# A change to a kernel

A Trainium2 kernel in Tile for eight cores. Each change is traced through the code before it is run; then its result is given, and at the end why.

## The inputs

From the reference program:

~~~python
kernel_name = 'mk_vit_tower_d1_tok_img1024_r4_64fd41'
~~~

The reference program's inputs, by name, type and shape, before any split over the cores:

~~~text
x: bfloat16 [4, 5, 128, 128]
L0_tok_W: bfloat16 [320, 256]
L0_tok_gamma: bfloat16 [256]
L0_attn_ln_w: bfloat16 [256]
L0_attn_ln_b: bfloat16 [256]
L0_attn_W_qkv: bfloat16 [256, 768]
L0_attn_b_qkv: bfloat16 [768]
L0_attn_W_proj: bfloat16 [256, 256]
L0_attn_b_proj: bfloat16 [256]
L0_ffn_router_w: bfloat16 [256, 8]
L0_ffn_w_in: bfloat16 [8, 256, 256]
L0_ffn_b_in: bfloat16 [8, 256]
L0_ffn_w_out: bfloat16 [8, 256, 256]
L0_ffn_b_out: bfloat16 [8, 256]
~~~

## The kernel

This version passes the check below.

~~~python
from concourse import bass, mybir
from concourse.replica_groups import get_cc_xor_peer_info
F32 = mybir.dt.float32
BF = mybir.dt.bfloat16
FP = mybir.dt.float16
ALU = mybir.AluOpType
ACTF = mybir.ActivationFunctionType
AX = mybir.AxisListType
ET = mybir.EngineType
EPS = 1e-5
SHIFT = 40.0
N = 256
def input_shard_spec():
    return {"x": (("core_a", "core_b"), None, None, None)}
def kernel(tc, ins, outs):
    nc = tc.nc
    V, S, G, T = nc.vector, nc.scalar, nc.gpsimd, nc.tensor
    out = outs[0]
    with (
        tc.sbuf_pool(name="sb", bufs=1) as sb,
        tc.psum_pool(name="pm", bufs=3) as pm,
    ):
        parts = [(0, 4), (4, 6), (6, 8)]
        got = [sb.tile([128, b - a, 256], BF, name="got%d" % a) for a, b in parts]
        mine = got[0][:, 0, :]
        lands = [got[0][:, 1:4, :], got[1][:], got[2][:]]
        with tc.manual_schedule():
            body(nc, tc, sb, pm, ins, mine, lands)
        with tc.collective(replica_groups=[list(range(8))], shared_outs=lands, sems=3) as cc:
            for arm in tc.SwitchCoreId([ET.Pool], n=128):
                r = arm.logical % 8
                if r:
                    to = get_cc_xor_peer_info(arm.logical, r)
                    i = next(i for i, (a, b) in enumerate(parts) if a <= r < b)
                    cc.remote_dma(got[i][:, r - parts[i][0], :], mine, remote_sem=cc.sems[i], pid=to.peer_pid, routing_id=to.peer_routing_id, dma_engine_mask=to.peer_dma_mask)
                else:
                    cc.wait_entry_barrier(synchronizes=[])
                    for i, (a, b) in enumerate(parts):
                        n = sum(get_cc_xor_peer_info(arm.logical + k, k).peer_dma_mask.bit_count() for k in range(max(a, 1), b))
                        cc.wait_inc(cc.sems[i], n, acquire=[lands[i]])
        for (a, b), t in zip(parts, got):
            nc.sync.dma_start(out=out[a // 2:b // 2].rearrange("b (p s) d -> p b (s d)", s=2), in_=t[:].rearrange("p (b s) d -> p b (s d)", s=2))
def body(nc, tc, sb, pm, ins, mine, blank):
    V, S, G, T = nc.vector, nc.scalar, nc.gpsimd, nc.tensor
    def pt(shape, dt=F32):
        return pm.tile(shape, dt, tag="m", name="pmt")
    def st(shape, dt, name):
        return sb.tile(shape, dt, name=name)
    S.preload_act_table_set("natural_log_exp_and_others")
    xt = st([40, 16, 128], BF, "xt")
    Wt = st([40, 8, 256], BF, "Wt")
    nc.sync.dma_start(out=Wt[:], in_=ins["L0_tok_W"][:, :].rearrange("(f q) d -> f q d", q=8))
    for c in range(5):
        (nc.sync if c < 4 else nc.gpsimd).dma_start(out=xt[8 * c:8 * c + 8], in_=ins["x"][0, c].rearrange("(h p) w -> p h w", p=8))
    gbc = st([128, 256], BF, "gbc")
    nc.sync.dma_start(out=gbc[:], in_=ins["L0_tok_gamma"][:].rearrange("(a b) -> a b", a=1).to_broadcast([128, 256]))
    cols = st([128, 6, 2], BF, "cols")
    def colload(i, ap, eng=nc.sync):
        with nc.allow_non_contiguous_dma("column"):
            eng.dma_start(out=cols[:, i, :], in_=ap.rearrange("(c p) -> p c", p=128))
    colload(0, ins["L0_tok_gamma"][:])
    colload(1, ins["L0_attn_ln_w"][:])
    wqkv = st([128, 2, 768], BF, "wqkv")
    nc.sync.dma_start(out=wqkv[:], in_=ins["L0_attn_W_qkv"][:, :].rearrange("(c p) n -> p c n", p=128))
    wp = st([128, 2, 256], BF, "wp")
    nc.sync.dma_start(out=wp[:], in_=ins["L0_attn_W_proj"][:, :].rearrange("(c p) n -> p c n", p=128))
    colload(2, ins["L0_attn_ln_b"][:])
    colload(3, ins["L0_attn_b_qkv"][0:256])
    colload(4, ins["L0_attn_b_qkv"][512:768])
    colload(5, ins["L0_attn_b_proj"][:])
    win = st([128, 8, 2, 256], BF, "win")
    wout = st([128, 8, 2, 256], BF, "wout")
    rw = st([128, 2, 8], BF, "rw")
    bin16 = st([128, 128], BF, "bin16")
    bout = st([8, 256], BF, "bout")
    nc.sync.dma_start(out=rw[:], in_=ins["L0_ffn_router_w"][:, :].rearrange("(c p) n -> p c n", p=128))
    for c in range(2):
        nc.sync.dma_start(out=win[:, :, c, :], in_=ins["L0_ffn_w_in"][:, c * 128:(c + 1) * 128, :].rearrange("e p n -> p e n"))
    for c in range(2):
        nc.sync.dma_start(out=wout[:, :, c, :], in_=ins["L0_ffn_w_out"][:, c * 128:(c + 1) * 128, :].rearrange("e p n -> p e n"))
    nc.sync.dma_start(out=bout[:], in_=ins["L0_ffn_b_out"][:, :])
    wz = st([128, 512], BF, "wz")
    V.memset(wz[:], 0.0)
    V.memset(bin16[:], 0.0)
    nc.sync.dma_start(out=bin16[0:16, :], in_=ins["L0_ffn_b_in"][:, :].rearrange("e (c n) -> (e c) n", n=128))
    idF = st([128, 128], FP, "idF")
    V.memset(idF[:], 0.0)
    Cm = st([128, 2, 257], FP, "Cm")
    V.memset(Cm[:, :, 0:256], -1.0 / N)
    V.memset(Cm[:, :, 256:257], 1.0 / N)
    mk = st([128, 2, 4], F32, "mk")
    V.memset(mk[:], 1.0)
    inv = st([128, 128], BF, "inv")
    V.memset(inv[:], 1.0 / N)
    inve = st([128, 128], BF, "inve")
    V.memset(inve[:], EPS * EPS / N)
    mh = st([128, 2], F32, "mh")
    V.memset(mh[:], -0.5)
    e3c = st([128, 1], F32, "e3c")
    V.memset(e3c[:], EPS ** 3)
    shc = st([128, 1], F32, "shc")
    V.memset(shc[:], -SHIFT)
    one1 = st([1, 1], F32, "one1")
    V.memset(one1[:], 1.0)
    va = st([128, 2, 16, 17], BF, "va")
    V.memset(va[:, :, :, 16:17], 1.0)
    pid = nc.partition_id(engines=[ET.DVE])
    own = pid % 2
    G.affine_select(out=idF[:], in_=idF[:], pattern=[[-1, 128]], compare_op=ALU.not_equal, fill=1.0, base=0, channel_multiplier=1)
    for c in range(2):
        blk = Cm[:, c, c * 128:(c + 1) * 128]
        G.affine_select(out=blk, in_=blk, pattern=[[-1, 128]], compare_op=ALU.not_equal, fill=255.0 / N, base=0, channel_multiplier=1)
    G.affine_select(out=mk[:], in_=mk[:], pattern=[[-16, 2], [-32, 4]], compare_op=ALU.is_ge, fill=0.0, base=0, channel_multiplier=1)
    G.affine_select(out=mk[:], in_=mk[:], pattern=[[16, 2], [32, 4]], compare_op=ALU.is_ge, fill=0.0, base=15, channel_multiplier=-1)
    ind = st([128, 16, 128], BF, "ind")
    G.tensor_copy(out=ind[:], in_=idF[:, 0:16].unsqueeze(2).to_broadcast([128, 16, 128]))
    for t in blank:
        G.memset(t, 0.0)
    mask = st([128, 2], F32, "mask")
    rwh = st([128, 2, 8], BF, "rwh")
    pwpool = tc.psum_pool(name="pw", bufs=1)
    pwp = pwpool.__enter__()
    pw = pwp.tile([128, 512], F32, tag="m", name="pw")
    def warm(n, cols=512):
        for _ in range(n):
            T.matmul(out=pw[:, 0:cols], lhsT=wz[:, 0:128], rhs=wz[:, 0:cols], start=True, stop=True)
    warm(8)
    colf = st([128, 6, 2], F32, "colf")
    gs = st([128, 2], F32, "gs")
    ct = st([128, 2], F32, "ct")
    CGC = st([128, 2, 257], FP, "CGC")
    V.tensor_reduce(out=gs[:, 0:1], in_=gbc[:], axis=AX.X, op=ALU.add)
    V.tensor_copy(out=colf[:, 0:2, :], in_=cols[:, 0:2, :])
    V.tensor_scalar(out=gs[:, 1:2], in0=gs[:, 0:1], scalar1=1.0 / (N * N), scalar2=None, op0=ALU.mult)
    V.tensor_scalar(out=ct[:], in0=colf[:, 0, :], scalar1=-1.0 / N, scalar2=gs[:, 1:2], op0=ALU.mult, op1=ALU.add)
    for c in range(2):
        V.tensor_scalar(out=CGC[:, c, 0:256], in0=gbc[:], scalar1=-1.0 / N, scalar2=ct[:, c:c + 1], op0=ALU.mult, op1=ALU.add)
        blk = CGC[:, c, c * 128:(c + 1) * 128]
        V.scalar_tensor_tensor(out=blk, in0=idF[:], scalar=colf[:, 0, c:c + 1], in1=blk, op0=ALU.mult, op1=ALU.add)
    V.tensor_scalar(out=CGC[:, :, 256:257], in0=ct[:].unsqueeze(2), scalar1=-1.0, scalar2=None, op0=ALU.mult)
    tb = st([128, 2, 2, 128], FP, "tb")
    tbf = tb[:].rearrange("p c a t -> p c (a t)")
    xv = xt[:].rearrange("f h w -> f (h w)").rearrange("f (t s q) -> f q s t", s=2, q=8)
    psA = tc.psum_pool(name="psA", bufs=4)
    pa = psA.__enter__()
    pT = [pt([128, 256]) for _ in range(2)]
    pu = [pa.tile([128, 512], F32, tag="s", name="pu") for _ in range(2)]
    pc = [pa.tile([128, 512], F32, tag="s", name="pc") for _ in range(2)]
    for d in range(2):
        for q in range(8):
            T.matmul(out=pT[d][:].rearrange("p (a t) -> p a t", a=2), lhsT=Wt[:, q, d * 128:(d + 1) * 128], rhs=xv[:, q], start=(q == 0), stop=(q == 7))
        S.copy(out=tbf[:, d], in_=pT[d][:])
    for k in range(2):
        for c in range(2):
            T.matmul(out=pu[c][:, 0:256], lhsT=CGC[:, k, c * 128:(c + 1) * 128], rhs=tbf[:, k], start=(k == 0), stop=(k == 1))
        for c in range(2):
            T.matmul(out=pc[c][:, 0:256], lhsT=Cm[:, k, c * 128:(c + 1) * 128], rhs=tbf[:, k], start=(k == 0), stop=(k == 1))
    ucl = st([128, 2, 256], FP, "ucl")
    sqU = st([128, 2, 256], BF, "sqU")
    sqT = st([128, 2, 256], BF, "sqT")
    uown = st([128, 2, 128], FP, "uown")
    town = st([128, 2, 128], FP, "town")
    sqo = st([128, 2, 2, 128], BF, "sqo")
    def own_copy(dst, src):
        V.tensor_copy(out=dst, in_=src[:, :, bass.ds(own * 128, 128)])
    def squ(c):
        S.activation(out=sqU[:, c], in_=pu[c][:, 0:256], func=ACTF.Square, scale=float((1 + EPS) ** 0.5))
    def sqt(c):
        S.activation(out=sqT[:, c], in_=pc[c][:, 0:256], func=ACTF.Square)
    def ucl_(c):
        V.tensor_scalar(out=ucl[:, c], in0=pu[c][:, 0:256], scalar1=colf[:, 1, c:c + 1], scalar2=None, op0=ALU.mult)
    warm(2, 256)
    ucl_(0)
    squ(1)
    sqt(0)
    ucl_(1)
    squ(0)
    sqt(1)
    own_copy(uown[:], ucl)
    own_copy(town[:], tbf)
    V.tensor_copy(out=colf[:, 2:6, :], in_=cols[:, 2:6, :])
    WpC = st([128, 2, 257], FP, "WpC")
    wm = st([128, 2], F32, "wm")
    wj = st([128, 2, 256], BF, "wj")
    for c in range(2):
        V.tensor_scalar(out=wj[:, c], in0=wp[:, c, :], scalar1=-1.0 / N, scalar2=0.0, op0=ALU.mult, op1=ALU.add, accum_out=wm[:, c:c + 1])
    own_copy(sqo[:, 0], sqU)
    own_copy(sqo[:, 1], sqT)
    pb = pt([128, 256])
    pk = pt([128, 2, 256])
    xA = pt([128, 512])
    pq = xA[:, 0:256].rearrange("p (g t) -> p g t", g=2)
    pbc = xA[:, 300:304]
    pst = xA[:, 304:306]
    s2bc = st([128, 256], F32, "s2bc")
    lnv = st([128, 256], F32, "lnv")
    def kmm(g, c):
        T.matmul(out=pk[:, g], lhsT=wqkv[:, c, 256 + 128 * g:384 + 128 * g], rhs=ucl[:, c], start=(c == 0), stop=(c == 1))
    T.matmul(out=pb[:], lhsT=inv[:], rhs=sqU[:, 1], start=True, stop=False)
    kmm(0, 0)
    T.matmul(out=pb[:], lhsT=inve[:], rhs=sqT[:, 0], start=False, stop=False)
    kmm(0, 1)
    T.matmul(out=pb[:], lhsT=inv[:], rhs=sqU[:, 0], start=False, stop=False)
    kmm(1, 0)
    T.matmul(out=pb[:], lhsT=inve[:], rhs=sqT[:, 1], start=False, stop=True)
    S.activation(out=lnv[:], in_=pb[:], func=ACTF.Ln, bias=e3c[:])
    S.activation(out=s2bc[:], in_=lnv[:], func=ACTF.Exp, scale=-0.5)
    kmm(1, 1)
    psA.__exit__(None, None, None)
    psB = tc.psum_pool(name="psB", bufs=2, reuse_waits="tile")
    ps = psB.__enter__()
    for j in range(4):
        for c in range(2):
            o0 = (128 * j) if j < 2 else (512 + 128 * (j - 2))
            T.matmul(out=pbc[:, j:j + 1], lhsT=wqkv[:, c, o0:o0 + 128], rhs=cols[:, 2, c:c + 1], start=(c == 0), stop=(c == 1))
    for g in range(2):
        for c in range(2):
            T.matmul(out=pq[:, g, :], lhsT=wqkv[:, c, 128 * g:128 * g + 128], rhs=uown[:, c], start=(c == 0), stop=(c == 1))
    for n in range(2):
        for c in range(2):
            T.matmul(out=pst[:, n:n + 1], lhsT=sqo[:, n, c], rhs=inv[:, 0:1], start=(c == 0), stop=(c == 1))
    V.tensor_reduce(out=mask[:], in_=mk[:], axis=AX.X, op=ALU.add)
    bqv = st([128, 4], F32, "bqv")
    mb = st([128, 2], F32, "mb")
    m = st([128, 4], F32, "m")
    rt = st([128, 2], F32, "rt")
    V.tensor_tensor(out=bqv[:], in0=pbc, in1=colf[:, 3:5, :].rearrange("p a b -> p (a b)"), op=ALU.add)
    V.tensor_scalar(out=rt[:, 0:1], in0=pst[:, 1:2], scalar1=EPS, scalar2=None, op0=ALU.add)
    V.tensor_scalar(out=mb[:], in0=bqv[:, 0:2], scalar1=mask[:, 1:2], scalar2=None, op0=ALU.mult)
    V.tensor_scalar(out=m[:, 2:3], in0=rt[:, 0:1], scalar1=EPS, scalar2=None, op0=ALU.mult)
    pv = pt([128, 2, 256])
    for half in range(2):
        for c in range(2):
            T.matmul(out=pv[:, half, :], lhsT=ucl[:, c, half * 128:half * 128 + 128], rhs=wqkv[:, c, 512:768], start=(c == 0), stop=(c == 1))
    pz = ps.tile([128, 8], F32, tag="s", name="pz")
    for half in range(2):
        T.matmul(out=pz[:, half:half + 1], lhsT=s2bc[0:1, half * 128:half * 128 + 128], rhs=one1[:], start=True, stop=True)
    warm(2, 256)
    kT = st([128, 2, 256], FP, "kT")
    qs = st([128, 2, 128], FP, "qs")
    qx = st([128, 2, 2, 128], FP, "qx")
    sown = s2bc[:, bass.ds(own * 128, 128)]
    def qs_(g):
        V.tensor_tensor(out=qs[:, g], in0=pq[:, g], in1=sown, op=ALU.mult)
    def kt_(g):
        V.tensor_tensor(out=kT[:, g], in0=pk[:, g], in1=s2bc[:], op=ALU.mult)
    def qx_(g, par):
        V.tensor_scalar(out=qx[:, g, par, :], in0=qs[:, g], scalar1=bqv[:, g:g + 1], scalar2=mask[:, par:par + 1], op0=ALU.add, op1=ALU.mult)
    s2c = st([128, 2], F32, "s2c")
    res = st([128, 257], FP, "res")
    qs_(0)
    kt_(0)
    S.activation(out=qx[:, 0, 1, :], in_=qs[:, 0], func=ACTF.Identity, scale=mask[:, 1:2], bias=mb[:, 0:1])
    qx_(0, 0)
    P = st([128, 4, 2, 2, 2, 128], BF, "P")
    o = st([128, 256], FP, "o")
    oT = st([128, 2, 128], FP, "oT")
    den = st([128, 16], F32, "den")
    def scores(u):
        g, a = u // 2, u % 2
        s = ps.tile([128, 2, 2, 2, 128], F32, tag="s", name="sc")
        for kc in range(2):
            for b in range(2):
                i = 2 * a + b
                T.matmul(out=s[:, b, kc].rearrange("p a t -> p (a t)"), lhsT=kT[32 * i:32 * i + 32, g, kc * 128:(kc + 1) * 128],
                         rhs=qx[32 * i:32 * i + 32, g].rearrange("p a t -> p (a t)"), start=True, stop=True)
        S.activation(out=P[:, u], in_=s[:], func=ACTF.Exp, scale=0.25, bias=shc[:])
    def av(u):
        po = pt([128, 4, 17])
        for j in range(4):
            for kc in range(2):
                T.matmul(out=po[:, j, :], lhsT=P[:, u, j // 2, kc, j % 2, :], rhs=va[:, kc, 4 * u + j, :], start=(kc == 0), stop=(kc == 1))
        dn = den[:, 4 * u:4 * u + 4]
        V.reciprocal(out=dn, in_=po[:, :, 16])
        V.tensor_tensor(out=o[:, 64 * u:64 * u + 64].rearrange("p (h e) -> p h e", e=16), in0=po[:, :, 0:16],
                        in1=dn.unsqueeze(2).to_broadcast([128, 4, 16]), op=ALU.mult)
    def trans(c):
        pot = pt([128, 128], FP)
        T.transpose(out=pot[:], in_=o[:, 128 * c:128 * c + 128], identity=idF[:])
        V.tensor_copy(out=oT[:, c, :], in_=pot[:])
    scores(0)
    scores(1)
    V.tensor_copy(out=s2c[:], in_=pz[:, 0:2])
    qs_(1)
    V.tensor_scalar(out=rt[:, 1:2], in0=pst[:, 0:1], scalar1=1.0 / (1 + EPS), scalar2=m[:, 2:3], op0=ALU.mult, op1=ALU.add)
    kt_(1)
    qx_(1, 0)
    qx_(1, 1)
    G.tensor_tensor(out=m[:, 0:2], in0=rt[:], in1=mh[:, 0:2], op=ALU.pow)
    G.tensor_tensor(out=m[:, 3:4], in0=m[:, 0:1], in1=m[:, 1:2], op=ALU.add)
    for half in range(2):
        V.tensor_scalar(out=va[:, half, :, 0:16], in0=pv[:, half, :].rearrange("p (h e) -> p h e", e=16), scalar1=s2c[:, half:half + 1], scalar2=None, op0=ALU.mult)
    pr = pt([128, 257])
    for c in range(2):
        T.matmul(out=pr[:], lhsT=town[:, c], rhs=CGC[:, c, :], start=(c == 0), stop=(c == 1))
    warm(2)
    scores(2)
    bvp = st([128, 2, 2], FP, "bvp")
    V.tensor_scalar(out=res[:, 0:256], in0=pr[:, 0:256], scalar1=m[:, 3:4], scalar2=None, op0=ALU.mult)
    V.tensor_scalar(out=res[:, 256:257], in0=pr[:, 256:257], scalar1=m[:, 0:1], scalar2=None, op0=ALU.mult)
    av(0)
    for c in range(2):
        V.tensor_scalar(out=WpC[:, c, 0:256], in0=wp[:, c, :], scalar1=wm[:, c:c + 1], scalar2=None, op0=ALU.add)
    V.tensor_scalar(out=WpC[:, :, 256:257], in0=wm[:].unsqueeze(2), scalar1=-1.0, scalar2=None, op0=ALU.mult)
    V.tensor_scalar(out=rwh[:], in0=rw[:], scalar1=0.5, scalar2=None, op0=ALU.mult)
    V.tensor_copy(out=bvp[:, 0], in_=bqv[:, 2:4])
    V.tensor_copy(out=bvp[:, 1], in_=colf[:, 5, :])
    warm(2)
    scores(3)
    S.preload_act_table_set("gelu_apprx_tanh_and_others")
    av(1)
    py = pt([128, 257])
    T.matmul(out=py[:], lhsT=idF[:], rhs=res[:], start=True, stop=False)
    for c in range(2):
        T.matmul(out=py[:], lhsT=bvp[:, 0, c:c + 1].to_broadcast([128, 128]), rhs=WpC[:, c, :], start=False, stop=False)
        T.matmul(out=py[:], lhsT=bvp[:, 1, c:c + 1].to_broadcast([128, 128]), rhs=Cm[:, c, :], start=False, stop=False)
    trans(0)
    warm(1)
    av(2)
    T.matmul(out=py[:], lhsT=oT[:, 0, :], rhs=WpC[:, 0, :], start=False, stop=False)
    av(3)
    psB.__exit__(None, None, None)
    psC = tc.psum_pool(name="psC", bufs=4, reuse_waits="tile")
    pep = psC.__enter__()
    pes = [pep.tile([128, 2, 2, 128], F32, tag="s", name="pe") for _ in range(4)]
    def binit(q):
        T.matmul(out=pes[q][:].rearrange("p e c t -> p (e c t)"), lhsT=bin16[:], rhs=ind[:, 4 * q:4 * q + 4].rearrange("k j t -> k (j t)"), start=True, stop=False)
    binit(0)
    binit(1)
    trans(1)
    binit(2)
    T.matmul(out=py[:], lhsT=oT[:, 1, :], rhs=WpC[:, 1, :], start=False, stop=True)
    binit(3)
    warm(4)
    h2 = st([128, 256], FP, "h2")
    junk = st([128, 256], BF, "junk")
    ss = st([128, 4], F32, "ss")
    dg = st([128, 128], FP, "dg")
    S.activation(out=junk[:], in_=py[:, 0:256], func=ACTF.Square, scale=1.0 / 16, accum_out=ss[:, 0:1])
    V.tensor_scalar(out=ss[:, 1:2], in0=ss[:, 0:1], scalar1=EPS, scalar2=None, op0=ALU.add)
    G.tensor_tensor(out=ss[:, 2:3], in0=ss[:, 1:2], in1=mh[:, 0:1], op=ALU.pow)
    V.tensor_copy(out=h2[:], in_=py[:, 0:256])
    V.tensor_copy(out=ss[:, 3:4], in_=py[:, 256:257])
    V.tensor_scalar(out=dg[:], in0=idF[:], scalar1=ss[:, 2:3], scalar2=None, op0=ALU.mult)
    x2T = st([128, 2, 128], BF, "x2T")
    px = [pt([128, 128]) for _ in range(2)]
    for c in range(2):
        T.matmul(out=px[c][:], lhsT=h2[:, c * 128:(c + 1) * 128], rhs=dg[:], start=True, stop=True)
    warm(3, 256)
    V.tensor_copy(out=x2T[:, 0, :], in_=px[0][:])
    S.copy(out=x2T[:, 1, :], in_=px[1][:])
    pl = pt([128, 8])
    for c in range(2):
        T.matmul(out=pl[:], lhsT=x2T[:, c, :], rhs=rwh[:, c, :], start=(c == 0), stop=(c == 1))
    hT = st([128, 8, 2, 128], BF, "hT")
    def inproj(n):
        for e in range(2):
            for c in range(2):
                for k in range(2):
                    T.matmul(out=pes[n][:, e, c, :], lhsT=win[:, 2 * n + e, k, c * 128:(c + 1) * 128], rhs=x2T[:, k, :], start=False, stop=(e == 1 and c == 1 and k == 1))
        S.activation(out=hT[:, 2 * n:2 * n + 2], in_=pes[n][:], func=ACTF.Gelu_apprx_tanh)
    acc = [st([128, 256], F32, "acc%d" % i)[:] for i in range(3)]
    gate = st([128, 8], F32, "gate")
    def outproj(e, pool=pm, tag="m"):
        y = pool.tile([128, 256], F32, tag=tag, name="y")
        for c in range(2):
            T.matmul(out=y[:], lhsT=hT[:, e, c, :], rhs=wout[:, e, c, :], start=(c == 0), stop=(c == 1))
        return y
    def gated(eng, y, e, dst, src):
        if src is None:
            eng.tensor_scalar(out=dst, in0=y[:], scalar1=gate[:, e:e + 1], scalar2=None, op0=ALU.mult)
        else:
            eng.scalar_tensor_tensor(out=dst, in0=y[:], scalar=gate[:, e:e + 1], in1=src, op0=ALU.mult, op1=ALU.add)
    gx = st([128, 5, 8], F32, "gx")
    top, ld, th, ex, gm = [gx[:, i, :] for i in range(5)]
    sm = st([128, 2], F32, "sm")
    V.max(out=top, in_=pl[:])
    S.activation(out=th, in_=pl[:], func=ACTF.Tanh, scale=-1.0, bias=gx[:, 0, 0:1])
    V.tensor_scalar(out=gm, in0=pl[:], scalar1=gx[:, 0, 1:2], scalar2=None, op0=ALU.is_ge)
    V.tensor_scalar(out=ld, in0=th, scalar1=1.0, scalar2=None, op0=ALU.add)
    V.reciprocal(out=ex, in_=ld)
    V.tensor_scalar(out=th, in0=ex, scalar1=-0.5, scalar2=0.0, op0=ALU.add, op1=ALU.add, accum_out=sm[:, 0:1])
    V.reciprocal(out=sm[:, 1:2], in_=sm[:, 0:1])
    V.scalar_tensor_tensor(out=gate[:], in0=th, scalar=sm[:, 1:2], in1=gm, op0=ALU.mult, op1=ALU.mult)
    gateh = st([128, 8], FP, "gateh")
    V.tensor_copy(out=gateh[:], in_=gate[:])
    A, B, C = acc
    tt = st([128, 2, 256], F32, "tt")
    gT = st([8, 128], FP, "gT")
    inproj(0)
    inproj(1)
    inproj(2)
    y0 = outproj(0)
    y1 = outproj(1, pwp)
    gated(V, y0, 0, B, None)
    S.activation(out=tt[:, 0], in_=y1[:], func=ACTF.Identity, scale=gate[:, 1:2])
    pgt = pt([8, 128], FP)
    T.transpose(out=pgt[:], in_=gateh[:], identity=idF[:])
    V.tensor_copy(out=gT[:], in_=pgt[:])
    y2 = outproj(2)
    gated(V, y2, 2, B, B)
    y3 = outproj(3, pep, "s")
    S.activation(out=tt[:, 1], in_=y3[:], func=ACTF.Identity, scale=gate[:, 3:4])
    G.tensor_tensor(out=C, in0=tt[:, 0], in1=tt[:, 1], op=ALU.add)
    inproj(3)
    y4 = outproj(4, pep, "s")
    gated(V, y4, 4, B, B)
    ph = pt([128, 256])
    T.matmul(out=ph[:], lhsT=idF[:], rhs=h2[:], start=True, stop=False)
    T.matmul(out=ph[:], lhsT=gT[:], rhs=bout[:], start=False, stop=True)
    y5 = outproj(5, pep, "s")
    V.scalar_tensor_tensor(out=A, in0=ph[:], scalar=ss[:, 3:4], in1=C, op0=ALU.add, op1=ALU.add)
    gated(V, y5, 5, B, B)
    y6 = outproj(6)
    gated(V, y6, 6, A, A)
    y7 = outproj(7, pep, "s")
    V.tensor_tensor(out=A, in0=A, in1=B, op=ALU.add)
    gated(V, y7, 7, mine, A)
    psC.__exit__(None, None, None)
    pwpool.__exit__(None, None, None)
~~~

## The check

Each version is built for the chip and then run in the instruction-level simulator with its race detector on. The run must end, and the outputs must be finite and agree with the reference within bounds. A version can fail by a data race, a semaphore race, a deadlock, NaN or inf, wrong values, a read of memory that it has not written, or a refusal by the build. The simulator fills memory that was never written with NaN and refuses most reads of bytes that still belong to an earlier tile. Tile gives a tile its slot at its first write; tiles of one tag take their slots in the order in which the code first writes them, while other ready work may be reordered; a deadlock over slots is found when the kernel is built.

## Change 1, to the kernel above

~~~diff
--- before.py
+++ after.py
@@ -20,26 +20,28 @@
         tc.sbuf_pool(name="sb", bufs=1) as sb,
         tc.psum_pool(name="pm", bufs=3) as pm,
     ):
-        parts = [(0, 4), (4, 6), (6, 8)]
+        parts = [(1, 2), (2, 4), (4, 6), (6, 8)]
+        mine = sb.tile([128, 256], BF, name="mine")
         got = [sb.tile([128, b - a, 256], BF, name="got%d" % a) for a, b in parts]
-        mine = got[0][:, 0, :]
-        lands = [got[0][:, 1:4, :], got[1][:], got[2][:]]
+        lands = [t[:] for t in got]
         with tc.manual_schedule():
-            body(nc, tc, sb, pm, ins, mine, lands)
-        with tc.collective(replica_groups=[list(range(8))], shared_outs=lands, sems=3) as cc:
+            body(nc, tc, sb, pm, ins, mine[:], lands)
+        nc.sync.dma_start(out=out[0].rearrange("(p s) d -> p s d", s=2)[:, 0], in_=mine[:])
+        with tc.collective(replica_groups=[list(range(8))], shared_outs=lands, sems=4) as cc:
             for arm in tc.SwitchCoreId([ET.Pool], n=128):
                 r = arm.logical % 8
                 if r:
                     to = get_cc_xor_peer_info(arm.logical, r)
                     i = next(i for i, (a, b) in enumerate(parts) if a <= r < b)
-                    cc.remote_dma(got[i][:, r - parts[i][0], :], mine, remote_sem=cc.sems[i], pid=to.peer_pid, routing_id=to.peer_routing_id, dma_engine_mask=to.peer_dma_mask)
+                    cc.remote_dma(got[i][:, r - parts[i][0], :], mine[:], remote_sem=cc.sems[i], pid=to.peer_pid, routing_id=to.peer_routing_id, dma_engine_mask=to.peer_dma_mask)
                 else:
                     cc.wait_entry_barrier(synchronizes=[])
                     for i, (a, b) in enumerate(parts):
-                        n = sum(get_cc_xor_peer_info(arm.logical + k, k).peer_dma_mask.bit_count() for k in range(max(a, 1), b))
+                        n = sum(get_cc_xor_peer_info(arm.logical + k, k).peer_dma_mask.bit_count() for k in range(a, b))
                         cc.wait_inc(cc.sems[i], n, acquire=[lands[i]])
-        for (a, b), t in zip(parts, got):
-            nc.sync.dma_start(out=out[a // 2:b // 2].rearrange("b (p s) d -> p b (s d)", s=2), in_=t[:].rearrange("p (b s) d -> p b (s d)", s=2))
+        nc.sync.dma_start(out=out[0].rearrange("(p s) d -> p s d", s=2)[:, 1], in_=got[0][:, 0, :])
+        for (a, b), t in zip(parts[1:], got[1:]):
+            nc.sync.dma_start(out=out[a // 2].rearrange("(p s) d -> p (s d)", s=2), in_=t[:].rearrange("p s d -> p (s d)"))
 def body(nc, tc, sb, pm, ins, mine, blank):
     V, S, G, T = nc.vector, nc.scalar, nc.gpsimd, nc.tensor
     def pt(shape, dt=F32):
@@ -65,15 +67,15 @@
     wp = st([128, 2, 256], BF, "wp")
     nc.sync.dma_start(out=wp[:], in_=ins["L0_attn_W_proj"][:, :].rearrange("(c p) n -> p c n", p=128))
     colload(2, ins["L0_attn_ln_b"][:])
+    rw = st([128, 2, 8], BF, "rw")
+    nc.sync.dma_start(out=rw[:], in_=ins["L0_ffn_router_w"][:, :].rearrange("(c p) n -> p c n", p=128))
     colload(3, ins["L0_attn_b_qkv"][0:256])
     colload(4, ins["L0_attn_b_qkv"][512:768])
     colload(5, ins["L0_attn_b_proj"][:])
     win = st([128, 8, 2, 256], BF, "win")
     wout = st([128, 8, 2, 256], BF, "wout")
-    rw = st([128, 2, 8], BF, "rw")
     bin16 = st([128, 128], BF, "bin16")
     bout = st([8, 256], BF, "bout")
-    nc.sync.dma_start(out=rw[:], in_=ins["L0_ffn_router_w"][:, :].rearrange("(c p) n -> p c n", p=128))
     for c in range(2):
         nc.sync.dma_start(out=win[:, :, c, :], in_=ins["L0_ffn_w_in"][:, c * 128:(c + 1) * 128, :].rearrange("e p n -> p e n"))
     for c in range(2):
@@ -85,9 +87,9 @@
     nc.sync.dma_start(out=bin16[0:16, :], in_=ins["L0_ffn_b_in"][:, :].rearrange("e (c n) -> (e c) n", n=128))
     idF = st([128, 128], FP, "idF")
     V.memset(idF[:], 0.0)
-    Cm = st([128, 2, 257], FP, "Cm")
+    Cm = st([128, 2, 265], FP, "Cm")
     V.memset(Cm[:, :, 0:256], -1.0 / N)
-    V.memset(Cm[:, :, 256:257], 1.0 / N)
+    V.memset(Cm[:, :, 264:265], 1.0 / N)
     mk = st([128, 2, 4], F32, "mk")
     V.memset(mk[:], 1.0)
     inv = st([128, 128], BF, "inv")
@@ -117,7 +119,6 @@
     for t in blank:
         G.memset(t, 0.0)
     mask = st([128, 2], F32, "mask")
-    rwh = st([128, 2, 8], BF, "rwh")
     pwpool = tc.psum_pool(name="pw", bufs=1)
     pwp = pwpool.__enter__()
     pw = pwp.tile([128, 512], F32, tag="m", name="pw")
@@ -128,7 +129,7 @@
     colf = st([128, 6, 2], F32, "colf")
     gs = st([128, 2], F32, "gs")
     ct = st([128, 2], F32, "ct")
-    CGC = st([128, 2, 257], FP, "CGC")
+    CGC = st([128, 2, 265], FP, "CGC")
     V.tensor_reduce(out=gs[:, 0:1], in_=gbc[:], axis=AX.X, op=ALU.add)
     V.tensor_copy(out=colf[:, 0:2, :], in_=cols[:, 0:2, :])
     V.tensor_scalar(out=gs[:, 1:2], in0=gs[:, 0:1], scalar1=1.0 / (N * N), scalar2=None, op0=ALU.mult)
@@ -137,7 +138,7 @@
         V.tensor_scalar(out=CGC[:, c, 0:256], in0=gbc[:], scalar1=-1.0 / N, scalar2=ct[:, c:c + 1], op0=ALU.mult, op1=ALU.add)
         blk = CGC[:, c, c * 128:(c + 1) * 128]
         V.scalar_tensor_tensor(out=blk, in0=idF[:], scalar=colf[:, 0, c:c + 1], in1=blk, op0=ALU.mult, op1=ALU.add)
-    V.tensor_scalar(out=CGC[:, :, 256:257], in0=ct[:].unsqueeze(2), scalar1=-1.0, scalar2=None, op0=ALU.mult)
+    V.tensor_scalar(out=CGC[:, :, 264:265], in0=ct[:].unsqueeze(2), scalar1=-1.0, scalar2=None, op0=ALU.mult)
     tb = st([128, 2, 2, 128], FP, "tb")
     tbf = tb[:].rearrange("p c a t -> p c (a t)")
     xv = xt[:].rearrange("f h w -> f (h w)").rearrange("f (t s q) -> f q s t", s=2, q=8)
@@ -165,27 +166,25 @@
         V.tensor_copy(out=dst, in_=src[:, :, bass.ds(own * 128, 128)])
     def squ(c):
         S.activation(out=sqU[:, c], in_=pu[c][:, 0:256], func=ACTF.Square, scale=float((1 + EPS) ** 0.5))
-    def sqt(c):
-        S.activation(out=sqT[:, c], in_=pc[c][:, 0:256], func=ACTF.Square)
+    cc0 = st([128, 256], FP, "cc0")
     def ucl_(c):
         V.tensor_scalar(out=ucl[:, c], in0=pu[c][:, 0:256], scalar1=colf[:, 1, c:c + 1], scalar2=None, op0=ALU.mult)
-    warm(2, 256)
     ucl_(0)
     squ(1)
-    sqt(0)
+    squ(0)
+    V.tensor_copy(out=cc0[:], in_=pc[0][:, 0:256])
+    V.tensor_tensor(out=sqT[:, 0], in0=cc0[:], in1=cc0[:], op=ALU.mult)
+    S.activation(out=sqT[:, 1], in_=pc[1][:, 0:256], func=ACTF.Square)
     ucl_(1)
-    squ(0)
-    sqt(1)
     own_copy(uown[:], ucl)
+    V.tensor_reduce(out=mask[:], in_=mk[:], axis=AX.X, op=ALU.add)
+    V.tensor_copy(out=colf[:, 2:6, :], in_=cols[:, 2:6, :])
+    own_copy(sqo[:, 0], sqU)
+    own_copy(sqo[:, 1], sqT)
     own_copy(town[:], tbf)
-    V.tensor_copy(out=colf[:, 2:6, :], in_=cols[:, 2:6, :])
-    WpC = st([128, 2, 257], FP, "WpC")
+    WpC = st([128, 2, 265], FP, "WpC")
     wm = st([128, 2], F32, "wm")
     wj = st([128, 2, 256], BF, "wj")
-    for c in range(2):
-        V.tensor_scalar(out=wj[:, c], in0=wp[:, c, :], scalar1=-1.0 / N, scalar2=0.0, op0=ALU.mult, op1=ALU.add, accum_out=wm[:, c:c + 1])
-    own_copy(sqo[:, 0], sqU)
-    own_copy(sqo[:, 1], sqT)
     pb = pt([128, 256])
     pk = pt([128, 2, 256])
     xA = pt([128, 512])
@@ -194,21 +193,18 @@
     pst = xA[:, 304:306]
     s2bc = st([128, 256], F32, "s2bc")
     lnv = st([128, 256], F32, "lnv")
+    kT = st([128, 2, 256], FP, "kT")
+    wpT = st([128, 2, 256], BF, "wpT")
     def kmm(g, c):
         T.matmul(out=pk[:, g], lhsT=wqkv[:, c, 256 + 128 * g:384 + 128 * g], rhs=ucl[:, c], start=(c == 0), stop=(c == 1))
     T.matmul(out=pb[:], lhsT=inv[:], rhs=sqU[:, 1], start=True, stop=False)
+    T.matmul(out=pb[:], lhsT=inv[:], rhs=sqU[:, 0], start=False, stop=False)
     kmm(0, 0)
     T.matmul(out=pb[:], lhsT=inve[:], rhs=sqT[:, 0], start=False, stop=False)
-    kmm(0, 1)
-    T.matmul(out=pb[:], lhsT=inv[:], rhs=sqU[:, 0], start=False, stop=False)
-    kmm(1, 0)
     T.matmul(out=pb[:], lhsT=inve[:], rhs=sqT[:, 1], start=False, stop=True)
     S.activation(out=lnv[:], in_=pb[:], func=ACTF.Ln, bias=e3c[:])
     S.activation(out=s2bc[:], in_=lnv[:], func=ACTF.Exp, scale=-0.5)
-    kmm(1, 1)
-    psA.__exit__(None, None, None)
-    psB = tc.psum_pool(name="psB", bufs=2, reuse_waits="tile")
-    ps = psB.__enter__()
+    kmm(0, 1)
     for j in range(4):
         for c in range(2):
             o0 = (128 * j) if j < 2 else (512 + 128 * (j - 2))
@@ -219,57 +215,67 @@
     for n in range(2):
         for c in range(2):
             T.matmul(out=pst[:, n:n + 1], lhsT=sqo[:, n, c], rhs=inv[:, 0:1], start=(c == 0), stop=(c == 1))
-    V.tensor_reduce(out=mask[:], in_=mk[:], axis=AX.X, op=ALU.add)
+    for c in range(2):
+        kmm(1, c)
+    psA.__exit__(None, None, None)
+    psB = tc.psum_pool(name="psB", bufs=4, reuse_waits="tile")
+    ps = psB.__enter__()
+    pwt = ps.tile([128, 2, 256], F32, tag="s", name="pwt")
+    pz = ps.tile([128, 64], F32, tag="s", name="pz")
+    for d in range(2):
+        for c in range(2):
+            T.matmul(out=pwt[:, d, 128 * c:128 * c + 128], lhsT=wp[:, c, 128 * d:128 * d + 128], rhs=idF[:], start=True, stop=True)
+    for i, M in ((0, Cm), (1, CGC)):
+        for b in range(2):
+            for c in range(2):
+                T.matmul(out=pz[:, 16 + 16 * i + 8 * b:24 + 16 * i + 8 * b], lhsT=M[:, c, 128 * b:128 * b + 128], rhs=rw[:, c, :], start=(c == 0), stop=(c == 1))
     bqv = st([128, 4], F32, "bqv")
-    mb = st([128, 2], F32, "mb")
     m = st([128, 4], F32, "m")
     rt = st([128, 2], F32, "rt")
     V.tensor_tensor(out=bqv[:], in0=pbc, in1=colf[:, 3:5, :].rearrange("p a b -> p (a b)"), op=ALU.add)
     V.tensor_scalar(out=rt[:, 0:1], in0=pst[:, 1:2], scalar1=EPS, scalar2=None, op0=ALU.add)
-    V.tensor_scalar(out=mb[:], in0=bqv[:, 0:2], scalar1=mask[:, 1:2], scalar2=None, op0=ALU.mult)
     V.tensor_scalar(out=m[:, 2:3], in0=rt[:, 0:1], scalar1=EPS, scalar2=None, op0=ALU.mult)
+    V.tensor_scalar(out=rt[:, 1:2], in0=pst[:, 0:1], scalar1=1.0 / (1 + EPS), scalar2=m[:, 2:3], op0=ALU.mult, op1=ALU.add)
+    for half in range(2):
+        T.matmul(out=pz[:, half:half + 1], lhsT=s2bc[0:1, half * 128:half * 128 + 128], rhs=one1[:], start=True, stop=True)
     pv = pt([128, 2, 256])
     for half in range(2):
         for c in range(2):
             T.matmul(out=pv[:, half, :], lhsT=ucl[:, c, half * 128:half * 128 + 128], rhs=wqkv[:, c, 512:768], start=(c == 0), stop=(c == 1))
-    pz = ps.tile([128, 8], F32, tag="s", name="pz")
-    for half in range(2):
-        T.matmul(out=pz[:, half:half + 1], lhsT=s2bc[0:1, half * 128:half * 128 + 128], rhs=one1[:], start=True, stop=True)
-    warm(2, 256)
-    kT = st([128, 2, 256], FP, "kT")
     qs = st([128, 2, 128], FP, "qs")
     qx = st([128, 2, 2, 128], FP, "qx")
     sown = s2bc[:, bass.ds(own * 128, 128)]
     def qs_(g):
         V.tensor_tensor(out=qs[:, g], in0=pq[:, g], in1=sown, op=ALU.mult)
-    def kt_(g):
-        V.tensor_tensor(out=kT[:, g], in0=pk[:, g], in1=s2bc[:], op=ALU.mult)
-    def qx_(g, par):
-        V.tensor_scalar(out=qx[:, g, par, :], in0=qs[:, g], scalar1=bqv[:, g:g + 1], scalar2=mask[:, par:par + 1], op0=ALU.add, op1=ALU.mult)
-    s2c = st([128, 2], F32, "s2c")
-    res = st([128, 257], FP, "res")
+    def qx_(g):
+        V.scalar_tensor_tensor(out=qx[:, g], in0=qs[:, g].unsqueeze(1).to_broadcast([128, 2, 128]), scalar=bqv[:, g:g + 1],
+                               in1=mask[:].unsqueeze(2).to_broadcast([128, 2, 128]), op0=ALU.add, op1=ALU.mult)
+    s2q = st([128, 2], F32, "s2q")
+    res = st([128, 265], FP, "res")
+    S.copy(out=kT[:, 0], in_=pk[:, 0])
     qs_(0)
-    kt_(0)
-    S.activation(out=qx[:, 0, 1, :], in_=qs[:, 0], func=ACTF.Identity, scale=mask[:, 1:2], bias=mb[:, 0:1])
-    qx_(0, 0)
+    qx_(0)
+    V.tensor_scalar(out=s2q[:], in0=pz[:, 0:2], scalar1=0.25, scalar2=None, op0=ALU.mult)
+    V.tensor_copy(out=Cm[:, :, 256:264], in_=pz[:, 16:32].rearrange("p (b n) -> p b n", b=2))
+    S.copy(out=wpT[:], in_=pwt[:])
     P = st([128, 4, 2, 2, 2, 128], BF, "P")
     o = st([128, 256], FP, "o")
     oT = st([128, 2, 128], FP, "oT")
     den = st([128, 16], F32, "den")
     def scores(u):
         g, a = u // 2, u % 2
-        s = ps.tile([128, 2, 2, 2, 128], F32, tag="s", name="sc")
         for kc in range(2):
+            s = ps.tile([128, 2, 2, 128], F32, tag="s", name="sc")
             for b in range(2):
                 i = 2 * a + b
-                T.matmul(out=s[:, b, kc].rearrange("p a t -> p (a t)"), lhsT=kT[32 * i:32 * i + 32, g, kc * 128:(kc + 1) * 128],
+                T.matmul(out=s[:, b].rearrange("p a t -> p (a t)"), lhsT=kT[32 * i:32 * i + 32, g, kc * 128:(kc + 1) * 128],
                          rhs=qx[32 * i:32 * i + 32, g].rearrange("p a t -> p (a t)"), start=True, stop=True)
-        S.activation(out=P[:, u], in_=s[:], func=ACTF.Exp, scale=0.25, bias=shc[:])
+            S.activation(out=P[:, u, kc], in_=s[:], func=ACTF.Exp, scale=s2q[:, kc:kc + 1], bias=shc[:])
     def av(u):
         po = pt([128, 4, 17])
         for j in range(4):
             for kc in range(2):
-                T.matmul(out=po[:, j, :], lhsT=P[:, u, j // 2, kc, j % 2, :], rhs=va[:, kc, 4 * u + j, :], start=(kc == 0), stop=(kc == 1))
+                T.matmul(out=po[:, j, :], lhsT=P[:, u, kc, j // 2, j % 2, :], rhs=va[:, kc, 4 * u + j, :], start=(kc == 0), stop=(kc == 1))
         dn = den[:, 4 * u:4 * u + 4]
         V.reciprocal(out=dn, in_=po[:, :, 16])
         V.tensor_tensor(out=o[:, 64 * u:64 * u + 64].rearrange("p (h e) -> p h e", e=16), in0=po[:, :, 0:16],
@@ -279,37 +285,40 @@
         T.transpose(out=pot[:], in_=o[:, 128 * c:128 * c + 128], identity=idF[:])
         V.tensor_copy(out=oT[:, c, :], in_=pot[:])
     scores(0)
+    for b in range(2):
+        for c in range(2):
+            T.matmul(out=pz[:, 48 + 8 * b:56 + 8 * b], lhsT=wpT[:, c, 128 * b:128 * b + 128], rhs=Cm[:, c, 256:264], start=(c == 0), stop=(c == 1))
+    V.tensor_copy(out=CGC[:, :, 256:264], in_=pz[:, 32:48].rearrange("p (b n) -> p b n", b=2))
+    qs_(1)
+    qx_(1)
+    V.tensor_copy(out=kT[:, 1], in_=pk[:, 1])
+    V.tensor_copy(out=WpC[:, :, 256:264], in_=pz[:, 48:64].rearrange("p (b n) -> p b n", b=2))
     scores(1)
-    V.tensor_copy(out=s2c[:], in_=pz[:, 0:2])
-    qs_(1)
-    V.tensor_scalar(out=rt[:, 1:2], in0=pst[:, 0:1], scalar1=1.0 / (1 + EPS), scalar2=m[:, 2:3], op0=ALU.mult, op1=ALU.add)
-    kt_(1)
-    qx_(1, 0)
-    qx_(1, 1)
     G.tensor_tensor(out=m[:, 0:2], in0=rt[:], in1=mh[:, 0:2], op=ALU.pow)
     G.tensor_tensor(out=m[:, 3:4], in0=m[:, 0:1], in1=m[:, 1:2], op=ALU.add)
     for half in range(2):
-        V.tensor_scalar(out=va[:, half, :, 0:16], in0=pv[:, half, :].rearrange("p (h e) -> p h e", e=16), scalar1=s2c[:, half:half + 1], scalar2=None, op0=ALU.mult)
-    pr = pt([128, 257])
+        V.tensor_scalar(out=va[:, half, :, 0:16], in0=pv[:, half, :].rearrange("p (h e) -> p h e", e=16), scalar1=s2q[:, half:half + 1], scalar2=4.0, op0=ALU.mult, op1=ALU.mult)
+    pr = pt([128, 265])
     for c in range(2):
         T.matmul(out=pr[:], lhsT=town[:, c], rhs=CGC[:, c, :], start=(c == 0), stop=(c == 1))
     warm(2)
     scores(2)
     bvp = st([128, 2, 2], FP, "bvp")
-    V.tensor_scalar(out=res[:, 0:256], in0=pr[:, 0:256], scalar1=m[:, 3:4], scalar2=None, op0=ALU.mult)
-    V.tensor_scalar(out=res[:, 256:257], in0=pr[:, 256:257], scalar1=m[:, 0:1], scalar2=None, op0=ALU.mult)
+    V.tensor_scalar(out=res[:, 0:264], in0=pr[:, 0:264], scalar1=m[:, 3:4], scalar2=None, op0=ALU.mult)
+    V.tensor_scalar(out=res[:, 264:265], in0=pr[:, 264:265], scalar1=m[:, 0:1], scalar2=None, op0=ALU.mult)
+    for c in range(2):
+        V.tensor_scalar(out=wj[:, c], in0=wp[:, c, :], scalar1=-1.0 / N, scalar2=0.0, op0=ALU.mult, op1=ALU.add, accum_out=wm[:, c:c + 1])
     av(0)
     for c in range(2):
         V.tensor_scalar(out=WpC[:, c, 0:256], in0=wp[:, c, :], scalar1=wm[:, c:c + 1], scalar2=None, op0=ALU.add)
-    V.tensor_scalar(out=WpC[:, :, 256:257], in0=wm[:].unsqueeze(2), scalar1=-1.0, scalar2=None, op0=ALU.mult)
-    V.tensor_scalar(out=rwh[:], in0=rw[:], scalar1=0.5, scalar2=None, op0=ALU.mult)
+    V.tensor_scalar(out=WpC[:, :, 264:265], in0=wm[:].unsqueeze(2), scalar1=-1.0, scalar2=None, op0=ALU.mult)
     V.tensor_copy(out=bvp[:, 0], in_=bqv[:, 2:4])
     V.tensor_copy(out=bvp[:, 1], in_=colf[:, 5, :])
     warm(2)
     scores(3)
     S.preload_act_table_set("gelu_apprx_tanh_and_others")
     av(1)
-    py = pt([128, 257])
+    py = pt([128, 265])
     T.matmul(out=py[:], lhsT=idF[:], rhs=res[:], start=True, stop=False)
     for c in range(2):
         T.matmul(out=py[:], lhsT=bvp[:, 0, c:c + 1].to_broadcast([128, 128]), rhs=WpC[:, c, :], start=False, stop=False)
@@ -336,85 +345,77 @@
     junk = st([128, 256], BF, "junk")
     ss = st([128, 4], F32, "ss")
     dg = st([128, 128], FP, "dg")
+    gx = st([128, 5, 8], F32, "gx")
+    top, ld, th, ex, gm = [gx[:, i, :] for i in range(5)]
+    sm = st([128, 2], F32, "sm")
+    gate = st([128, 8], FP, "gate")
     S.activation(out=junk[:], in_=py[:, 0:256], func=ACTF.Square, scale=1.0 / 16, accum_out=ss[:, 0:1])
     V.tensor_scalar(out=ss[:, 1:2], in0=ss[:, 0:1], scalar1=EPS, scalar2=None, op0=ALU.add)
     G.tensor_tensor(out=ss[:, 2:3], in0=ss[:, 1:2], in1=mh[:, 0:1], op=ALU.pow)
+    V.max(out=top, in_=py[:, 256:264])
     V.tensor_copy(out=h2[:], in_=py[:, 0:256])
-    V.tensor_copy(out=ss[:, 3:4], in_=py[:, 256:257])
+    V.tensor_scalar(out=ld, in0=py[:, 256:264], scalar1=gx[:, 0, 0:1], scalar2=-0.5, op0=ALU.subtract, op1=ALU.mult)
+    V.tensor_scalar(out=gm, in0=py[:, 256:264], scalar1=gx[:, 0, 1:2], scalar2=None, op0=ALU.is_ge)
+    V.tensor_copy(out=ss[:, 3:4], in_=py[:, 264:265])
     V.tensor_scalar(out=dg[:], in0=idF[:], scalar1=ss[:, 2:3], scalar2=None, op0=ALU.mult)
+    S.activation(out=th, in_=ld, func=ACTF.Tanh, scale=ss[:, 2:3])
     x2T = st([128, 2, 128], BF, "x2T")
     px = [pt([128, 128]) for _ in range(2)]
     for c in range(2):
         T.matmul(out=px[c][:], lhsT=h2[:, c * 128:(c + 1) * 128], rhs=dg[:], start=True, stop=True)
     warm(3, 256)
+    V.tensor_scalar(out=ld, in0=th, scalar1=1.0, scalar2=None, op0=ALU.add)
     V.tensor_copy(out=x2T[:, 0, :], in_=px[0][:])
     S.copy(out=x2T[:, 1, :], in_=px[1][:])
-    pl = pt([128, 8])
-    for c in range(2):
-        T.matmul(out=pl[:], lhsT=x2T[:, c, :], rhs=rwh[:, c, :], start=(c == 0), stop=(c == 1))
+    V.reciprocal(out=ex, in_=ld)
+    V.tensor_scalar(out=th, in0=ex, scalar1=-0.5, scalar2=0.0, op0=ALU.add, op1=ALU.add, accum_out=sm[:, 0:1])
+    V.reciprocal(out=sm[:, 1:2], in_=sm[:, 0:1])
+    V.scalar_tensor_tensor(out=gate[:], in0=th, scalar=sm[:, 1:2], in1=gm, op0=ALU.mult, op1=ALU.mult)
     hT = st([128, 8, 2, 128], BF, "hT")
+    hg = st([128, 8, 2, 128], BF, "hg")
+    gT = st([8, 128], FP, "gT")
     def inproj(n):
         for e in range(2):
             for c in range(2):
                 for k in range(2):
                     T.matmul(out=pes[n][:, e, c, :], lhsT=win[:, 2 * n + e, k, c * 128:(c + 1) * 128], rhs=x2T[:, k, :], start=False, stop=(e == 1 and c == 1 and k == 1))
         S.activation(out=hT[:, 2 * n:2 * n + 2], in_=pes[n][:], func=ACTF.Gelu_apprx_tanh)
-    acc = [st([128, 256], F32, "acc%d" % i)[:] for i in range(3)]
-    gate = st([128, 8], F32, "gate")
-    def outproj(e, pool=pm, tag="m"):
-        y = pool.tile([128, 256], F32, tag=tag, name="y")
-        for c in range(2):
-            T.matmul(out=y[:], lhsT=hT[:, e, c, :], rhs=wout[:, e, c, :], start=(c == 0), stop=(c == 1))
-        return y
-    def gated(eng, y, e, dst, src):
-        if src is None:
-            eng.tensor_scalar(out=dst, in0=y[:], scalar1=gate[:, e:e + 1], scalar2=None, op0=ALU.mult)
-        else:
-            eng.scalar_tensor_tensor(out=dst, in0=y[:], scalar=gate[:, e:e + 1], in1=src, op0=ALU.mult, op1=ALU.add)
-    gx = st([128, 5, 8], F32, "gx")
-    top, ld, th, ex, gm = [gx[:, i, :] for i in range(5)]
-    sm = st([128, 2], F32, "sm")
-    V.max(out=top, in_=pl[:])
-    S.activation(out=th, in_=pl[:], func=ACTF.Tanh, scale=-1.0, bias=gx[:, 0, 0:1])
-    V.tensor_scalar(out=gm, in0=pl[:], scalar1=gx[:, 0, 1:2], scalar2=None, op0=ALU.is_ge)
-    V.tensor_scalar(out=ld, in0=th, scalar1=1.0, scalar2=None, op0=ALU.add)
-    V.reciprocal(out=ex, in_=ld)
-    V.tensor_scalar(out=th, in0=ex, scalar1=-0.5, scalar2=0.0, op0=ALU.add, op1=ALU.add, accum_out=sm[:, 0:1])
-    V.reciprocal(out=sm[:, 1:2], in_=sm[:, 0:1])
-    V.scalar_tensor_tensor(out=gate[:], in0=th, scalar=sm[:, 1:2], in1=gm, op0=ALU.mult, op1=ALU.mult)
-    gateh = st([128, 8], FP, "gateh")
-    V.tensor_copy(out=gateh[:], in_=gate[:])
-    A, B, C = acc
-    tt = st([128, 2, 256], F32, "tt")
-    gT = st([8, 128], FP, "gT")
+    def bcast(i):
+        t = pt([128, 4, 128])
+        for j in range(4):
+            T.matmul(out=t[:, j, :], lhsT=gate[:, 4 * i + j:4 * i + j + 1].to_broadcast([128, 128]), rhs=idF[:], start=True, stop=True)
+        return t
+    def weigh(t, e, k):
+        V.tensor_tensor(out=hg[:, e:e + k], in0=hT[:, e:e + k], in1=t[:, e % 4:e % 4 + k].unsqueeze(2).to_broadcast([128, k, 2, 128]), op=ALU.mult)
     inproj(0)
     inproj(1)
+    g0 = bcast(0)
     inproj(2)
-    y0 = outproj(0)
-    y1 = outproj(1, pwp)
-    gated(V, y0, 0, B, None)
-    S.activation(out=tt[:, 0], in_=y1[:], func=ACTF.Identity, scale=gate[:, 1:2])
-    pgt = pt([8, 128], FP)
-    T.transpose(out=pgt[:], in_=gateh[:], identity=idF[:])
+    inproj(3)
+    g1 = bcast(1)
+    pgt = pwp.tile([8, 128], FP, tag="m", name="pgt")
+    T.transpose(out=pgt[:], in_=gate[:], identity=idF[:])
+    ph = [pt([128, 128]), pwp.tile([128, 128], F32, tag="m", name="ph1")]
+    weigh(g0, 0, 2)
     V.tensor_copy(out=gT[:], in_=pgt[:])
-    y2 = outproj(2)
-    gated(V, y2, 2, B, B)
-    y3 = outproj(3, pep, "s")
-    S.activation(out=tt[:, 1], in_=y3[:], func=ACTF.Identity, scale=gate[:, 3:4])
-    G.tensor_tensor(out=C, in0=tt[:, 0], in1=tt[:, 1], op=ALU.add)
-    inproj(3)
-    y4 = outproj(4, pep, "s")
-    gated(V, y4, 4, B, B)
-    ph = pt([128, 256])
-    T.matmul(out=ph[:], lhsT=idF[:], rhs=h2[:], start=True, stop=False)
-    T.matmul(out=ph[:], lhsT=gT[:], rhs=bout[:], start=False, stop=True)
-    y5 = outproj(5, pep, "s")
-    V.scalar_tensor_tensor(out=A, in0=ph[:], scalar=ss[:, 3:4], in1=C, op0=ALU.add, op1=ALU.add)
-    gated(V, y5, 5, B, B)
-    y6 = outproj(6)
-    gated(V, y6, 6, A, A)
-    y7 = outproj(7, pep, "s")
-    V.tensor_tensor(out=A, in0=A, in1=B, op=ALU.add)
-    gated(V, y7, 7, mine, A)
+    weigh(g0, 2, 2)
+    weigh(g1, 4, 2)
+    weigh(g1, 6, 1)
+    weigh(g1, 7, 1)
+    def half(h):
+        return slice(128 * h, 128 * h + 128)
+    def outproj(e, h):
+        for c in range(2):
+            T.matmul(out=ph[h][:], lhsT=hg[:, e, c, :], rhs=wout[:, e, c, half(h)], start=False, stop=(e == 7 and c == 1))
+    for h in range(2):
+        T.matmul(out=ph[h][:], lhsT=idF[:], rhs=h2[:, half(h)], start=True, stop=False)
+        T.matmul(out=ph[h][:], lhsT=gT[:], rhs=bout[:, half(h)], start=False, stop=False)
+    for e in range(7):
+        for h in range(2):
+            outproj(e, h)
+    for h in range(2):
+        outproj(7, h)
+    S.activation(out=mine[:, half(0)], in_=ph[0][:], func=ACTF.Identity, bias=ss[:, 3:4])
+    V.tensor_scalar(out=mine[:, half(1)], in0=ph[1][:], scalar1=ss[:, 3:4], scalar2=None, op0=ALU.add)
     psC.__exit__(None, None, None)
     pwpool.__exit__(None, None, None)
~~~

### Trace

**Step 1. The diff, hunk by hunk.**
- `kernel`: `mine` becomes its own SBUF tile. `parts` starts at 1, there are four `lands` and four sems, and `out[0]` is stored in two halves.
- `rw` is loaded earlier.
- `Cm`, `CGC`, `WpC`, `res`, `pr` and `py` grow from 257 to 265 columns. 256:264 carry router logits and 264 carries the mean.
- Squares: `cc0` is squared on VectorE, and `warm(2, 256)` goes.
- `psB` goes from `bufs=2` two-bank tiles to `bufs=4` one-bank tiles. `pwt` and `pz` use tag "s".
- `kT` is left unscaled and `s2q` scales the Exp. `scores` allocates one tile per `kc`, and `P` is reindexed.
- Routing reads `py[:, 256:264]`, and `gate` becomes FP16.
- Expert tail: `bcast`, `weigh`, and accumulation in `ph[0]` and `ph[1]`.

**Step 2. Collective.** For r=1, `i`=0 and the write goes to `got[0][:, 0, :]`. For r=2 or 3, `i`=1 with index 0 or 1. For r=7, `i`=3 with index 1. The wait sums `range(a, b)`: k=1; 2,3; 4,5; 6,7, one sem each. Every `lands[i]` is a whole tile, zeroed by `G.memset(t, 0.0)`. Stores: `out[0]` s=0 from `mine`, s=1 from `got[0]`, then `out[1]`, `out[2]`, `out[3]` for a=2,4,6. All eight slots are covered, and `mine` is only read after the body.

**Step 3. Are the new columns written before use, and are they the right numbers?** `pz[:, 16 + 16 * i + 8 * b:...]` gives 16:24 and 24:32 for `Cm`, and 32:40 and 40:48 for `CGC`. Both matrices are symmetric (CGC entry: γᵢδ − γᵢ/N − γⱼ/N + S/N²), so using M as `lhsT` gives M·rw. `pwt[:, d, 128c..]` is the transpose of `wp[:, c, 128d..]`, so `wpT` has n on partitions. `pz[:, 48:64]` is then wp·(Cm·rw), which needs `Cm[:, :, 256:264]`; VectorE copies that before `scores(0)`. `CGC` 256:264 is copied before `pr`, `WpC` 256:264 before `py`. Column 264 of each is written by the memset or a tensor_scalar. In `res`, 0:264 takes `m[:, 3:4]` and 264 takes `m[:, 0:1]`. No unwritten column reaches `py`.

**Step 4. Router.** `ld` = −0.5(logit − top), and Tanh with `scale=ss[:, 2:3]` gives tanh(0.5·rstd·(top − logit)). The old form had the 0.5 in `rwh`. The scale is positive, so max and `is_ge` keep the same choice. `ss[:, 2:3]` comes from the GpSimd pow before it. The values agree.

**Step 5. Attention scaling.** Score tiles have keys on partitions, so a per-key factor is a per-partition scale: `scale=s2q[:, kc:kc + 1]` with `s2q` = 0.25·s2. `va` uses `s2q`·4 = s2. `qx_` computes (qs + bqv)·mask over [128,2,128]. `P[:, u, kc, j // 2, j % 2]` matches s[:, b, par]. Values agree here too.

**Step 6. Slots.** psB slots: pwt=0, pz=1, then scores(0) kc0=2 and kc1=3, scores(1) kc0=0. Slot 0 needs the `wpT` copy, issued before `scores(0)`. Slot 1 needs the last `pz` reader, the `WpC` copy, which VectorE has before `scores(1)`; its PE producer precedes `scores(1)` too. There is no cycle. pm runs pT, pT, pb, pk, xA, pv, pr, po and so on. At the tail px takes the two slots beside `py`, and `bcast(0)`, `bcast(1)` and `ph[0]` need only finished readers. In pwp the order is pw, pgt, ph1, and ph1 waits for the `gT` copy, which waits only for `weigh(g0, 0, 2)`. Banks: 3+1+4 = 8.

**Step 7. Which banks do the score matmuls write?** Old tile: `[128, 2, 2, 2, 128]` F32, 4096 bytes per partition. Output `s[:, b, kc]` has a stride of 2·2·128·4 = 2048 bytes in b, so b=0 lies in one bank and b=1 in the next. Row tile 2a wrote only the first bank and row tile 2a+1 only the second.

New tile: `s = ps.tile([128, 2, 2, 128], F32, ...)`, 2048 bytes, exactly one bank. `s[:, b]` has a stride of 1024 bytes. Running u=0, kc=0:
- b=0: i=0, `kT[0:32]` and `qx[0:32]`, row tile 0, bytes 0:1024 of slot 2.
- b=1: i=1, `kT[32:64]` and `qx[32:64]`, row tile 32, bytes 1024:2048 of slot 2.

Both outputs cover all 128 partitions, so every quadrant is shared. The middle trip u=1, kc=1 has i=2,3 (rows 64 and 96), again in one bank. The last trip u=3, kc=1 repeats this with rows 64 and 96.

**Step 8. Does anything order the two writes?** Each has K=32, and the row groups differ. The Trainium skill's TensorE page says matmuls in distinct row groups run concurrently, with starts about 4 ns apart. Its PSUM page says that different row tiles may not access the same bank at the same time, that the ISA cannot restrict this, and that software must synchronise them; 256 columns per matmul is well above the size at which the error was measured. Could Tile supply the order? Both writes are TensorE instructions in one tensor, and such a pair gets queue order only, which is not enough across row tiles. No instruction between b=0 and b=1 waits on the first. Disjoint columns do not help, since the conflict is by bank and quadrant. This one stays open: it is an unordered PSUM bank conflict on every one of the eight trips.

**Step 9. Other shared banks.** `pz` takes K=128 matmuls and then K=1 ones from `s2bc[0:1]`; these all start at row 0, so they are not two row tiles of one mode. `ph` mixes K=128 with K=8 (`gT`), also starting at row 0. `ph[0]` is read by ScalarE and `ph[1]` by VectorE, in different banks (pm and pwp). `pk` is read by ScalarE and later VectorE within one tile, which Tile serialises by bank.

**Step 10. Operand legality.** `weigh` has one PSUM input and at most three free dims. `bcast` uses a step-0 stationary operand with FP16 `idF`. `cc0` feeds both inputs of one VectorE op from the same quadrants. GpSimd touches only SBUF. Nothing is refused here.

**Step 11. Weighing.** Arithmetic, slots, the collective and the expert tail all close. The one fault found is in `scores`: merging b=0 and b=1 into one bank removes the separation between row tiles. It is present on every schedule, first at `scores(0)`. The forecast is a PSUM bank conflict reported as a data race; the remaining doubt is whether the detector follows row tiles.

Verdict before the run: it fails with a data race (chance of passing: 27 in 100).

### Result

The version failed with a data race.

~~~text
concourse.bass_interp.WorkerRaceCondition: Worker process crashed during simulation: 1 (exit code 1), 2 (exit code 1), 3 (exit code 1), 4 (exit code 1), 5 (exit code 1), 6 (exit code 1), 7 (exit code 1), 8 (exit code 1)
Worker 1 raised bass_rust.PsumBankConflict: PSUM bank conflict (core 0): PE WRITE(sc_349) and the earlier PE WRITE(sc_349) both use PSUM bank 6, partitions 0-31, and nothing orders them: the earlier instruction is PE instruction #148 and engine PE is only synchronized with PE instructions through #112. PSUM collision: two Tensor Engine matmuls from different row tiles (stationary operands at SBUF partitions 0 and 32, tiling mode 32x128) write the same PSUM bank quadrant (partitions 0-127 and 0-127) without ordering. The PE array runs different row tiles of one tiling mode concurrently; on trn2 [cut]
Prior Instruction I-350 :  PE Matmult wait:S[DVE_88]>=38 out=[dt.float32@sc_349_set:[[512, 128], [1, 256]]] in=[dt.float16@qx_336_set:[[512, 32], [1, 256]], dt.float16@kT_275_set:[[512, 32], [1, 128]]] start_tensor_calc=True stop_tensor_calc=True tile_size=(32, 128) tile_position=(0, 0) ldweights=False  layer=timed_kernel
Current Instruction I-351 :  PE Matmult out=[dt.float32@sc_349_set+256:[[512, 128], [1, 256]]] in=[dt.float16@qx_336_set+16384:[[512, 32], [1, 256]], dt.float16@kT_275_set+16384:[[512, 32], [1, 128]]] start_tensor_calc=True stop_tensor_calc=True tile_size=(32, 128) tile_position=(32, 0) ldweights=False  update:S[PE_88]+=6 layer=timed_kernel
Prior Instruction Traceback:
File "kernel.py", line 28, in kernel
body(nc, tc, sb, pm, ins, mine[:], lands)
File "kernel.py", line 287, in body
scores(0)
File "kernel.py", line 271, in scores
T.matmul(out=s[:, b].rearrange("p a t -> p (a t)"), lhsT=kT[32 * i:32 * i + 32, g, kc * 128:(kc + 1) * 128],
~~~

## Trying a fix

Steps 7 and 8 found this fault: `sc_349` is the first `s`, I-350 is `b=0` at SBUF partition 0 and I-351 is `b=1` at partition 32, offset 256 floats, both in PSUM bank 6. A repair must give each `b` its own bank.

~~~diff
--- before.py
+++ after.py
@@ -265,11 +265,12 @@
     def scores(u):
         g, a = u // 2, u % 2
-        for kc in range(2):
+        for b in range(2):
             s = ps.tile([128, 2, 2, 128], F32, tag="s", name="sc")
-            for b in range(2):
-                i = 2 * a + b
-                T.matmul(out=s[:, b].rearrange("p a t -> p (a t)"), lhsT=kT[32 * i:32 * i + 32, g, kc * 128:(kc + 1) * 128],
+            i = 2 * a + b
+            for kc in range(2):
+                T.matmul(out=s[:, kc].rearrange("p a t -> p (a t)"), lhsT=kT[32 * i:32 * i + 32, g, kc * 128:(kc + 1) * 128],
                          rhs=qx[32 * i:32 * i + 32, g].rearrange("p a t -> p (a t)"), start=True, stop=True)
-            S.activation(out=P[:, u, kc], in_=s[:], func=ACTF.Exp, scale=s2q[:, kc:kc + 1], bias=shc[:])
+            for kc in range(2):
+                S.activation(out=P[:, u, kc, b], in_=s[:, kc], func=ACTF.Exp, scale=s2q[:, kc:kc + 1], bias=shc[:])
     def av(u):
         po = pt([128, 4, 17])
~~~

Each one-bank tile now takes both `kc` from one row tile, and its slot is reused only after its two Exps. Two tiles per `scores` call keep the slot order and the eight banks. `P[:, u, kc, b]` matches the index in `av`, and each Exp keeps its own `s2q` column. The new cost is four Exps per call. What weighs against a pass is the code after `scores(0)`, which never ran, above all expert choice from logits held partly in FP16. Chance of passing: 80 in 100.

The patched version passed the check.

The run confirms that the conflict is gone and no second fault shows in the simulator; the patched version was not run on a chip. It cures the fault without a wait between the two row tiles and keeps `bufs=4` and the one-bank tiles. Separate banks were not the only repair, as the "must" above has it: a wait that orders the `b=1` write after the `b=0` write would also have removed the conflict. It gives up one tile per `kc` and one Exp for both `b`: 16 Exps in all, where the change had eight. The printed code shows no other place to mend.

## Why change 1 failed

The rule that decides the case is in the message and in the Trainium skill's PSUM page: different row tiles may not write one PSUM bank at once, and software must order them. Queue order does not.

Before the change, `s[:, b, kc]` put the two values of b 512 fp32 apart, so each row tile had a bank to itself. The second write to each bank, kc=1, came from the same row tile. A chip would be harmed: the page measured error 1004 from four fp32 columns per matmul, and here there are 256.

The trace in hindsight. Steps 7 and 8 decided it, and the run bears them out.

Step 9 holds: `pes`, which it does not mention, takes only K=128 matmuls, so no second row tile writes its banks. Recounted, the eight slots, 4096 and 2048 bytes, eight score tiles and 3+1+4 banks hold. Step 6 says too much where the `gT` copy "waits only for `weigh(g0, 0, 2)`": the copy also waits for the transpose that writes `pgt`, which makes no cycle.

The doubt of step 11, whether the detector follows row tiles, is settled: it does. With the patched version passing, no second fault was hidden behind the first in the simulator.

To carry over. When a PSUM tile is reshaped or split and its matmuls take operands from different row groups, recompute the byte stride between their outputs. Where two row tiles of one tiling mode write the same quadrants of one bank, give each its own bank or order the writes with a wait or an explicit drain.
